# Causal attention over token-id counts, projection, normalisation and a ternary linear layer

A Trainium2 kernel in raw Bass, and a series of changes to it. Each change is traced through the code, then its result is given.

The kernel normalises a small table of T rows, projects it to queries, keys and values, and builds causal counts of each id for the 128-token tiles. After a setup phase every engine runs `body(p)` over pairs of tiles, with 12 slots per pair, one for each group of up to three heads in each tile. In a slot pe writes scores into one of the two `sc` banks, ACT takes exponentials into `W`, Pool or DVE weights them by the counts into `WC`, pe transposes them into one of the two `ring` banks, and ACT copies that bank into `WT` for the attention matmuls. Later slots carry the projection, the normalisation and the ternary layer through the `tl` banks, and SP stores the rows. All order between engines comes from explicit semaphores, and in `body` most of their expected values are computed from the pair and slot numbers.

## The inputs

The reference program's inputs, by name, type and shape:

~~~text
x: int32 [4, 1024]
L0_tok_catid_time_matrix: float32 [168, 512]
L0_attn_Wq: float32 [512, 512]
L0_attn_Wk: float32 [512, 512]
L0_attn_Wv: float32 [512, 512]
L0_attn_Wp: float32 [512, 512]
L0_ffn_weight: float32 [512, 512]
L0_ffn_bias: float32 [512]
~~~

## The kernel

This version passes the check below. Parts that the changes do not touch are left out, as marked.

~~~python
from contextlib import ExitStack
import concourse.bass as bass
from concourse import mybir
ALU = mybir.AluOpType
ACT = mybir.ActivationFunctionType
AX = mybir.AxisListType
F32 = mybir.dt.float32
F16 = mybir.dt.float16
BF16 = mybir.dt.bfloat16
I32 = mybir.dt.int32
U32 = mybir.dt.uint32
ABSMAX = bass.bass_isa.ReduceOp.absmax
RADD = bass.bass_isa.ReduceOp.add
P = 128
LN_EPS = 1e-5
QUANT_EPS = 1e-10
NEG = -1e30
EXPONENT = 0x7F800000
X_SCALE = 1024.0
def lm_tower_kernel(nc, ids, table, wq_t, wk_t, wv_t, wp_t, wf_t, bias, out, probs_dram):
    B, S = ids.shape
    T, D = table.shape
    H = 16
    HD = D // H
    TB = T - P
    NT = B * S // P
    TPB = S // P
    PAIRS = NT // 2
    KC = D // P
    HG = 3
    NG = -(-H // HG)
    SLOTS = 2 * NG
    UH = 4
    GU = H // UH
    heads = [list(range(HG * g, min(HG * g + HG, H))) for g in range(NG)]
    HB0 = HG * (NG // 2)
    V1 = HD + 1
    LW, LT, LA = 1, 3, 4
    O_AT = (LA + NG - 1, LA + NG + 1)
    OT_AT = O_AT[1] + 1
    OL_AT = OT_AT + 1
    H_AT = {OL_AT + 1: range(0, 6), OL_AT + 2: range(6, 12)}
    N_AT = OL_AT + 3
    ST_AT = N_AT + 1
    XN_AT = ST_AT + 1
    XT_AT = XN_AT + 1
    XL_AT = XT_AT + 1
    Y_AT = {XL_AT + 1: range(0, 2), XL_AT + 2: range(2, 8)}
    B_AT = XL_AT + 1
    OUT_AT = XL_AT + 3
    BY_DVE = (5,)
    WP_AT, WF_AT = (0, 6), (0, 8)
    MASK_AT = ((1, 0), (1, 2), (2, 0))
    KLO_BY_POOL = [(2, 2), (2, 3), (3, 0), (3, 1), (3, 2), (3, 3)]
    COUNTS_AHEAD = 12
    G_AT = (7, 10, 11, 11)
    PEELED = 3
    INV_SQRT = float(HD) ** -0.5
    ctx = ExitStack()
    with ctx:
        def sb(name, shape, dt):
            return ctx.enter_context(nc.sbuf_tensor(name, shape, dt))
        def sem(name):
            return ctx.enter_context(nc.semaphore(name))
        def pb(name):
            return ctx.enter_context(nc.psum_tensor(name, [P, 512], F32))
# ... lines 67 to 121 left out
        NW, NWT = 3, 3
# ... lines 123 to 126 left out
        W = sb("W", [P, NW, HG, T], F32)
        WC = sb("WC", [P, NW, HG * T], F32)
        WT = sb("WT", [P, NWT, 4, P], F32)
# ... lines 130 to 154 left out
        s_qs, s_qhi, s_qlo = (sem(n) for n in ("qs_set", "qhi_set", "qlo_set"))
        s_ks, s_khi, s_klo, s_kst, s_kst_pool = (sem(n) for n in ("ks_set", "khi_set", "klo_set", "kstack_in", "kstack_in_by_pool"))
        s_va, s_vb, s_vrest = (sem(n) for n in ("va_set", "vb_set", "vrest_in"))
        s_wphi, s_wplo = (sem(n) for n in ("wphi_set", "wplo_set"))
        s_wabs, s_wsum, s_thr, s_wneg, s_wtern = (sem(n) for n in ("wabs_set", "wsum_set", "thr_set", "wneg_set", "wtern_set"))
        s_ohrow, s_ohcol, s_ohsum, s_cnt_ps, s_cnt, s_mask = (sem(n) for n in ("ohrow_set", "ohcol_set", "ohsum_set", "count_psum", "count_set", "mask_set"))
        s_ring_zero, s_ring_in, s_ring_out = sem("ring_zero"), sem("ring_filled"), sem("ring_evacuated")
        s_score, s_nb, s_e = (sem(n) for n in ("scores_ready", "shift_ready", "exp_ready"))
        s_wpool, s_wdve = sem("weighted_by_pool"), sem("weighted_by_dve")
        s_q4 = [sem(f"q4_in{u}") for u in range(GU)]
        s_av, s_now, s_mnow = sem("attended"), sem("count_now_set"), sem("mask_now_set")
        s_rden, s_o, s_ot, s_ohi, s_olo = (sem(n) for n in ("rden_set", "o_ready", "oT_psum", "ohi_ready", "olo_ready"))
        s_h, s_h2, s_st, s_mv, s_vs, s_rstd, s_h2b = (sem(n) for n in ("h_psum", "h2_ready", "stats_ready", "meanvar_ready", "varscaled", "rstd_ready", "h2b_ready"))
# ... lines 168 to 171 left out
        ids_flat = ids.rearrange("b s -> (b s)")
        def known(p):
            return p.__class__ is int
        def group_behind(p, j, lag):
            back = (j - lag) // SLOTS
            q, jj = p + back, (j - lag) % SLOTS
            if known(p) and not 0 <= q < PAIRS:
                return None
            return q, jj
        def tile_behind(p, j, at):
            if (j - at) % NG:
                return None
            d = (j - at) // NG
            q, s = p + d // 2, d % 2
            if known(p) and not 0 <= q < PAIRS:
                return None
            return q, s
        def gkey(p, j, more=0):
            return p * SLOTS + (j + more)
        def nkey(p, s, more=0):
            return p * 2 + (s + more)
        def wait(eng, s, value):
            if not known(value) or value > 0:
                eng.wait_ge(s, value)
        assert all(G_AT[u] > NG + (UH * u + UH - 1) // HG - 1 for u in range(GU))
        def units_after(j):
            return [u for u in range(GU) if G_AT[u] == j]
        def by_dve(jj):
            return jj % NG in BY_DVE
        DVE_SLOTS = [jj for jj in range(SLOTS) if by_dve(jj)]
        POOL_SLOTS = [jj for jj in range(SLOTS) if not by_dve(jj)]
        def wait_weighted(eng, q, jj):
            if by_dve(jj):
                eng.wait_ge(s_wdve, (q * len(DVE_SLOTS) + (DVE_SLOTS.index(jj) + 1)) * 2)
            else:
                eng.wait_ge(s_wpool, (q * len(POOL_SLOTS) + (POOL_SLOTS.index(jj) + 1)) * 2)
# ... lines 208 to 211 left out
        PER_PAIR = len(uses)
        def ring_index(p, kind, i):
            if known(p) and p < 0:
                return i
            at = uses.index((kind, i))
            if known(p) and p >= PAIRS - 1:
                lost = (GU if p == PAIRS else 0) + sum(k == "g" for k, _ in uses[:at]) * (p == PAIRS - 1)
                return GU - LT + PER_PAIR * p + at - lost
            return p * PER_PAIR + (GU - LT + at)
        def ring_bank(kind, i):
            return (GU - LT + uses.index((kind, i))) % 2
        def ring_of_group(p, j):
            return ring_index(p + (j + LT) // SLOTS, "t", (j + LT) % SLOTS)
        assert PER_PAIR % 2 == 0
        def bank_at(p, kind, i):
            if known(p):
                return ring[ring_index(p, kind, i) % 2]
            return ring[ring_bank(kind, i)]
        def weight(eng, ops, q, jj, c, done):
            n = len(heads[jj % NG])
            eng.wait_ge(s_e, gkey(q, jj, 1))
            if not known(q) or gkey(q, jj) >= NW:
                eng.wait_ge(s_ring_in, ring_of_group(q + (jj - NW) // SLOTS, (jj - NW) % SLOTS) + 1)
            w = W[:, jj % NW, 0:n, :]
            wide = WC[:, jj % NW, 0:n * P].rearrange("p (a t) -> p a t", a=n)
            rest = WC[:, jj % NW, n * P:n * T].rearrange("p (a t) -> p a t", a=n)
            ops.tensor_tensor(wide, w[:, :, 0:P], c[:, :, 0:P].to_broadcast([P, n, P]), ALU.mult).then_inc(done, 1)
            ops.tensor_tensor(rest, w[:, :, P:T], c[:, :, P:T].to_broadcast([P, n, TB]), ALU.mult).then_inc(done, 1)
        block = ctx.enter_context(nc.Block())
        @block.sync
        def _(sp):
            sp.dma_start(tbl[:, 0, :], table[0:P, :]).then_inc(s_tbl, 16)
            sp.dma_start(tbl[0:TB, 1, :], table[P:T, :]).then_inc(s_tbl, 16)
            sp.dma_start(ids_col[:], ids_flat.rearrange("(n p) -> p n", p=P), allow_slow_non_contiguous=True).then_inc(s_ids_col, 16)
            sp.dma_start(wk[:], wk_t.rearrange("(c p) n -> p c n", p=P)).then_inc(s_wk, 16)
            sp.dma_start(ids_row[:], ids_flat.rearrange("(a n) -> a n", a=1).to_broadcast([P, B * S])).then_inc(s_ids_row, 16)
            sp.dma_start(wq[:], wq_t.rearrange("(c p) n -> p c n", p=P)).then_inc(s_wq, 16)
            sp.dma_start(wv[:], wv_t.rearrange("(c p) n -> p c n", p=P)).then_inc(s_wv, 16)
            sp.wait_ge(s_probs, 2)
            sp.dma_start(probs_rows[0:P, :], probs[:, 0, :]).then_inc(s_pdram, 16)
            sp.dma_start(probs_rows[P:T, :], probs[0:TB, 1, :]).then_inc(s_pdram, 16)
            sp.dma_start(wp[:], wp_t.rearrange("(c p) n -> p c n", p=P)).then_inc(s_wp, 16)
            sp.dma_start(wf[:], wf_t.rearrange("(c p) n -> p c n", p=P)).then_inc(s_wf, 16)
            sp.dma_start(bias_b[:], bias.rearrange("(a d) -> a d", a=1).to_broadcast([P, D])).then_inc(s_bias, 16)
            sp.wait_ge(s_khi, 1)
            for r in (0, 1):
                for a in range(4):
                    sp.dma_start(kstack[HD * r:HD * r + HD, a::4, :], khi[HD * a:HD * a + HD, :, :]).then_inc(s_kst, 16)
            sp.wait_ge(s_klo, 1)
            for r in (2, 3):
                for a in range(4):
                    if (r, a) not in KLO_BY_POOL:
                        sp.dma_start(kstack[HD * r:HD * r + HD, a::4, :], klo[HD * a:HD * a + HD, :, :]).then_inc(s_kst, 16)
            sp.wait_ge(s_vb, 2)
            sp.wait_ge(s_zero, 2)
            for a in range(HG):
                n = len(range(a, H, HG))
                sp.dma_start(v_rest[TB * a:TB * a + TB, 0:n, V1 * a:V1 * a + V1], v_b[:, a::HG, :]).then_inc(s_vrest, 16)
            def spread(p, u):
                for odd in range(2):
                    for half in range(2):
                        sp.dma_start(q4[64 * half:64 * half + 64, UH * u + odd:UH * u + UH:2, :],
                                     qx[64 * odd:64 * odd + 64, u, :, :]).then_inc(s_q4[u], 16)
            for u in range(GU):
                sp.wait_ge(s_ring_out, u + 1)
                spread(0, u)
            def body(p):
                for j in range(SLOTS):
                    if not known(p) or p < PAIRS - 1:
                        for u in units_after(j):
                            sp.wait_ge(s_ring_out, ring_index(p, "g", u) + 1)
                            spread(p, u)
                    if (t := tile_behind(p, j, OUT_AT)) is not None:
                        q, s = t
                        sp.wait_ge(s_out, nkey(q, s, 1))
                        sp.dma_start(out_rows[bass.ds(q * (2 * P) + s * P, P), :], y[:, s, :]).then_inc(s_store[s], 16)
            for p in range(PEELED):
                body(p)
            with sp.Fori(PEELED, PAIRS - 1) as p:
                body(p)
            body(PAIRS - 1)
            body(PAIRS)
            body(PAIRS + 1)
            for s in range(2):
                sp.wait_ge(s_store[s], 16 * PAIRS)
        @block.gpsimd
        def _(pool):
# ... lines 299 to 305 left out
            nc.gpsimd.memset(neg_half[:], -0.5).then_inc(s_const, 1)
            pool.wait_ge(s_const, 6)
            nc.gpsimd.affine_select(out=ident[:], in_=ident[:], compare_op=ALU.not_equal, fill=1.0, base=0,
                                    pattern=[[-1, P]], channel_multiplier=1).then_inc(s_const, 1)
# ... lines 310 to 313 left out
            nc.gpsimd.memset(ones16[:], 1.0).then_inc(s_const, 1)
            nc.gpsimd.memset(amax[:], 0.0).then_inc(s_zero, 1)
            nc.gpsimd.memset(v_rest[:], 0.0).then_inc(s_zero, 1)
            nc.gpsimd.memset(qstack[:, 1], 0.0).then_inc(s_zero, 1)
            pool.wait_ge(s_var0, 2)
            nc.gpsimd.tensor_tensor(rstd0[:, 0:1], var0[:, 0:1], neg_half[:, 0:1], ALU.pow).then_inc(s_rstd0, 1)
            nc.gpsimd.tensor_tensor(rstd0[0:TB, 1:2], var0[0:TB, 1:2], neg_half[0:TB, 0:1], ALU.pow).then_inc(s_rstd0, 1)
            pool.wait_ge(s_ids_col, 16)
            def fetch_ids(q, s):
                nc.gpsimd.tensor_copy(prow_id[:, s:s + 1], ids_col[:, bass.ds(q * 2 + s, 1)]).then_inc(s_pid, 1)
            def fetch(s):
                nc.gpsimd.indirect_dma_start(
                    prow[:, s, :], None, probs_rows[:, :],
                    bass.IndirectOffsetOnAxis(prow_id[:, s:s + 1].bitcast(U32), 0)).then_inc(s_prow[s], 16)
            for s in range(2):
                fetch_ids(0, s)
            pool.wait_ge(s_pdram, 32)
            pool.wait_ge(s_pid, 2)
            for s in range(2):
                fetch(s)
            def reduce_amax(w0, w1):
                nc.gpsimd.partition_all_reduce(gmax[:, w0:w1, :].rearrange("p a b -> p (a b)"),
                                               amax[:, w0:w1, :].rearrange("p a b -> p (a b)"), P, ABSMAX).then_inc(s_gmax, 1)
            pool.wait_ge(s_amax, 5)
            reduce_amax(0, 2)
            pool.wait_ge(s_klo, 1)
            for i, (r, a) in enumerate(KLO_BY_POOL):
                if i == len(KLO_BY_POOL) // 2:
                    pool.wait_ge(s_amax, 7)
                    reduce_amax(2, 4)
                nc.gpsimd.dma_start(kstack[HD * r:HD * r + HD, a::4, :], klo[HD * a:HD * a + HD, :, :]).then_inc(s_kst_pool, 16)
            pool.wait_ge(s_wabs, 1)
            nc.gpsimd.partition_all_reduce(wsum[:], wabs[:], P, RADD).then_inc(s_wsum, 1)
            pool.wait_ge(s_cnt, NT)
            pool.wait_ge(s_bias, 16)
            def body(p):
                for j in range(SLOTS):
                    if (t := group_behind(p, j, LW)) is not None and not by_dve(j - LW):
                        q, jj = t
                        if jj % NG == 0:
                            pool.wait_ge(s_now, nkey(q, jj // NG, 1))
                        weight(pool, nc.gpsimd, q, jj, count_now[:, jj // NG:jj // NG + 1, :], s_wpool)
                    if (t := tile_behind(p, j, ST_AT)) is not None:
                        q, s = t
                        pool.wait_ge(s_vs, nkey(q, s, 1))
                        wait(pool, s_xn, nkey(q, s, -1))
                        nc.gpsimd.tensor_tensor(rstd[:, s:s + 1], vs[:, s:s + 1], neg_half[:, 0:1],
                                                ALU.pow).then_inc(s_rstd, 1)
                    if (t := tile_behind(p, j, B_AT)) is not None:
                        q, s = t
                        more = not known(q) or q < PAIRS - 1
                        pool.wait_ge(s_h2, nkey(q, s, 1))
                        if more:
                            fetch_ids(q + 1, s)
                        wait(pool, s_out, nkey(q, s, -1))
                        if more:
                            pool.wait_ge(s_pid, nkey(q, s, 3))
                        nc.gpsimd.tensor_tensor(h2b[:, s, :], h2[:, s, :], bias_b[:], ALU.add).then_inc(s_h2b, 1)
                        if more:
                            fetch(s)
# ... lines 374 to 381 left out
        def _(act):
            for c, n in ((0, P), (1, TB)):
                act.wait_ge(s_nmax, c + 1)
                nc.scalar.activation(probs[0:n, c, :], tbl[0:n, c, :], ACT.Exp, bias=nmax[0:n, c:c + 1],
                                     accum_out=esum[0:n, c:c + 1]).then_inc(s_exp0, 1)
            for half in range(2):
                act.wait_ge(s_lntt_ps, half + 1)
                nc.scalar.copy(lnt_t[:, 2 * half:2 * half + 2, :],
                               tl[half][:, 0:2 * T].rearrange("p (c t) -> p c t", t=T)).then_inc(s_lntt, 1)
            def evacuate_counts(e):
                act.wait_ge(s_cnt_ps, e + 1)
                for b in range(2):
                    nc.scalar.copy(count[:, (2 * (e % 2) + b) * TPB + e // 2, :],
                                   tl[e % 2][:, b * T:b * T + T]).then_inc(s_cnt, 1)
            for e in range(COUNTS_AHEAD):
                evacuate_counts(e)
            act.wait_ge(s_zero, 3)
            for kc, n in ((0, P), (1, TB)):
                act.wait_ge(s_qs, kc + 1)
                src = qs[0:n, kc, :].rearrange("p (h d) -> p h d", h=H)
                nc.scalar.copy(qstack[0:n, kc, :, 0, :], src).then_inc(s_qhi, 1)
            act.wait_ge(s_ks, 2)
            nc.scalar.copy(khi[:], ks[:]).then_inc(s_khi, 1)
            for e in range(COUNTS_AHEAD, 2 * TPB):
                evacuate_counts(e)
            def evacuate_gather(u, bank):
                nc.scalar.copy(qx[:, u, :, :], bank[:].rearrange("p (v i) -> p v i", v=2)).then_inc(s_ring_out, 1)
            for u in range(GU):
                act.wait_ge(s_ring_in, u + 1)
                evacuate_gather(u, sc[u % 2])
            act.wait_ge(s_wf, 16)
            act.wait_ge(s_ohrow, 2)
            nc.scalar.activation(ids_row[:, 0:KC * D].bitcast(F32), wf[:].rearrange("p c n -> p (c n)"), ACT.Abs,
                                 accum_out=wabs[:]).then_inc(s_wabs, 1)
            act.wait_ge(s_up, 2)
            act.wait_ge(s_wabs, 1)
            nc.scalar.activation(wp_hi, wp[:], ACT.Copy, scale=up[:, 3:4]).then_inc(s_wphi, 1)
            def body(p):
                for j in range(SLOTS):
                    if (t := group_behind(p, j, LT)) is not None:
                        q, jj = t
                        act.wait_ge(s_ring_in, ring_index(p, "t", j) + 1)
                        wait(act, s_av, gkey(q, jj, 1 - NWT))
                        used = (HG + 1 if len(heads[jj % NG]) == HG else 2) * P
                        nc.scalar.copy(WT[:, jj % NWT, 0:used // P, :], bank_at(p, "t", j)[:, 0:used].rearrange(
                            "p (a i) -> p a i", i=P)).then_inc(s_ring_out, 1)
                    if not known(p) or p < PAIRS - 1:
                        for u in units_after(j):
                            act.wait_ge(s_ring_in, ring_index(p, "g", u) + 1)
                            act.wait_ge(s_q4[u], p * 64 + 64)
                            evacuate_gather(u, bank_at(p, "g", u))
                    if group_behind(p, j, 0) is not None:
                        n = len(heads[j % NG])
                        act.wait_ge(s_nb, gkey(p, j, 1))
                        if not known(p) or gkey(p, j) >= NW:
                            wait_weighted(act, p + (j - NW) // SLOTS, (j - NW) % SLOTS)
                        for a in range(n):
                            ex = nc.scalar.activation(W[:, j % NW, a, :], sc[j % 2][:, a * T:a * T + T], ACT.Exp,
                                                      bias=nb[:, j % 4, a:a + 1], scale=-1.0)
                        ex.then_inc(s_e, 1)
                    if (t := tile_behind(p, j, OT_AT)) is not None:
                        q, s = t
                        act.wait_ge(s_ot, nkey(q, s, 1))
                        wait(act, s_h, nkey(q, s, -1))
                        nc.scalar.copy(o_hi[:, s], tl[s][:].rearrange("p (c i) -> p c i", c=KC)).then_inc(s_ohi, 1)
                    if (t := tile_behind(p, j, XT_AT)) is not None:
                        q, s = t
                        act.wait_ge(s_xt, nkey(q, s, 1))
                        wait(act, s_y, nkey(q, s, -1))
                        nc.scalar.copy(x_hi[:, s], tl[s][:].rearrange("p (c i) -> p c i", c=KC)).then_inc(s_xhi, 1)
            for p in range(PEELED):
                body(p)
            with act.Fori(PEELED, PAIRS - 1) as p:
                body(p)
            body(PAIRS - 1)
            body(PAIRS)
            body(PAIRS + 1)
        @block.vector
        def _(dve):
            nc.vector.memset(ring[1][:], 0.0).then_inc(s_ring_zero, 1)
            dve.wait_ge(s_tbl, 32)
            for c, n in ((0, P), (1, TB)):
                nc.vector.tensor_reduce(nmax[0:n, c:c + 1], tbl[0:n, c, :], AX.X, ALU.max,
                                        negate=True).then_inc(s_nmax, 1)
            for c, n in ((0, P), (1, TB)):
                dve.wait_ge(s_exp0, c + 1)
# ... lines 468 to 480 left out
            def one_hot(b):
                nc.vector.tensor_tensor(
                    oh_col[:, b], ids_col[:, b * TPB:(b + 1) * TPB].unsqueeze(2).to_broadcast([P, TPB, T]),
                    id_free[:].unsqueeze(1).to_broadcast([P, TPB, T]), ALU.is_equal).then_inc(s_ohcol, 1)
            one_hot(0)
            for c, n in ((0, P), (1, TB)):
# ... lines 487 to 513 left out
            def scale_up(i, w0, w1):
                dve.wait_ge(s_gmax, i + 1)
                nc.vector.tensor_reduce(kmax[:, w0:w1], gmax[:, w0:w1, :], AX.X, ALU.max).then_inc(s_kmax, 1)
                dve.wait_ge(s_kmax, 4 * i + 1)
                nc.vector.tensor_scalar(kmag[:, w0:w1], kmax[:, w0:w1], 1e-18, None, ALU.max).then_inc(s_kmax, 1)
                dve.wait_ge(s_kmax, 4 * i + 2)
                nc.vector.tensor_scalar(power[:, w0:w1].bitcast(U32), kmag[:, w0:w1].bitcast(U32), EXPONENT, None,
                                        ALU.bitwise_and).then_inc(s_kmax, 1)
                nc.vector.tensor_scalar(upinv[:, w0:w1].bitcast(U32), kmag[:, w0:w1].bitcast(U32), EXPONENT, EXPONENT,
                                        ALU.bitwise_and, ALU.bitwise_xor).then_inc(s_kmax, 1)
                dve.wait_ge(s_kmax, 4 * i + 4)
                nc.vector.tensor_scalar(up[:, w0:w1], upinv[:, w0:w1], 4096.0, None, ALU.mult).then_inc(s_up, 1)
# ... lines 526 to 530 left out
            for kc, n in ((0, P), (1, TB)):
                nc.vector.tensor_scalar(qs[0:n, kc, :], sc[kc][0:n, :], up[0:n, 0:1], None, ALU.mult).then_inc(s_qs, 1)
            for c in range(2):
                nc.vector.tensor_scalar(ks[:, 2 * c:2 * c + 2, :].rearrange("p c t -> p (c t)"), av[c][:, 0:2 * T],
                                        up[:, 1:2], None, ALU.mult).then_inc(s_ks, 1)
            for kc, n in ((0, P), (1, TB)):
                dve.wait_ge(s_qs, kc + 1)
                dve.wait_ge(s_qhi, kc + 1)
                nc.vector.tensor_tensor(qstack[0:n, kc, :, 1, :], qs[0:n, kc, :].rearrange("p (h d) -> p h d", h=H),
                                        qstack[0:n, kc, :, 0, :], ALU.subtract).then_inc(s_qlo, 1)
            dve.wait_ge(s_khi, 1)
            dve.wait_ge(s_ks, 2)
            nc.vector.tensor_tensor(klo[:], ks[:], khi[:], ALU.subtract).then_inc(s_klo, 1)
            for c, n in ((0, P), (1, TB)):
                dve.wait_ge(s_v_ps, c + 1)
                nc.vector.tensor_reduce(amax[0:n, 2, c:c + 1], ring[c][0:n, :], AX.X, ALU.max,
                                        apply_absolute_value=True).then_inc(s_amax, 1)
            scale_up(1, 2, 4)
            dve.wait_ge(s_up, 2)
            nc.vector.tensor_scalar(v_b[:, :, 0:HD], ring[1][0:TB, :].rearrange("p (h d) -> p h d", h=H), up[0:TB, 2:3],
                                    None, ALU.mult).then_inc(s_vb, 1)
            nc.vector.memset(v_b[:, :, HD:V1], 1.0).then_inc(s_vb, 1)
            nc.vector.tensor_scalar(v_a[:, :, 0:HD], ring[0][:].rearrange("p (h d) -> p h d", h=H), up[:, 2:3],
                                    None, ALU.mult).then_inc(s_va, 1)
            nc.vector.memset(v_a[:, :, HD:V1], 1.0).then_inc(s_va, 1)
            dve.wait_ge(s_cnt, NT)
            def make_mask(b):
                h = slice(b * TPB, (b + 1) * TPB)
                nc.vector.tensor_scalar(mask[:, h, :], count[:, h, :], 0.0, NEG, ALU.is_equal, ALU.mult).then_inc(s_mask, 1)
            make_mask(0)
            def prepare_wp():
                nc.vector.tensor_tensor(downs[:, 1:2], power[:, 2:3], power[:, 3:4], ALU.mult).then_inc(s_downs, 1)
                dve.wait_ge(s_downs, 2)
                nc.vector.tensor_scalar(down[:, 1:2], downs[:, 1:2], 2.0 ** -26, None, ALU.mult).then_inc(s_down, 1)
                dve.wait_ge(s_wphi, 1)
                nc.vector.scalar_tensor_tensor(out=wp_lo.rearrange("p c n -> p (c n)"),
                                               in0=wp[:].rearrange("p c n -> p (c n)"), scalar=up[:, 3:4],
                                               in1=wp_hi.rearrange("p c n -> p (c n)"), op0=ALU.mult,
                                               op1=ALU.subtract).then_inc(s_wplo, 1)
            def prepare_wf():
                dve.wait_ge(s_wsum, 1)
                nc.vector.tensor_scalar(thr[:, 0:1], wsum[:], 1.0 / (D * D), None, ALU.mult).then_inc(s_thr, 1)
                dve.wait_ge(s_thr, 1)
                nc.vector.tensor_scalar(thr[:, 1:2], thr[:, 0:1], QUANT_EPS, 0.5, ALU.add, ALU.mult).then_inc(s_thr, 1)
                nc.vector.tensor_scalar(thr[:, 3:4], thr[:, 0:1], 1.0 / X_SCALE, None, ALU.mult).then_inc(s_thr, 1)
                dve.wait_ge(s_thr, 3)
                nc.vector.tensor_scalar(thr[:, 2:3], thr[:, 1:2], -1.0, None, ALU.mult).then_inc(s_thr, 1)
                dve.wait_ge(s_thr, 4)
                nc.vector.tensor_scalar(wneg, wf[:], thr[:, 2:3], None, ALU.is_lt).then_inc(s_wneg, 1)
                dve.wait_ge(s_wneg, 1)
                nc.vector.scalar_tensor_tensor(out=wtern.rearrange("p c n -> p (c n)"),
                                               in0=wf[:].rearrange("p c n -> p (c n)"), scalar=thr[:, 1:2],
                                               in1=wneg.rearrange("p c n -> p (c n)"), op0=ALU.is_gt,
                                               op1=ALU.subtract).then_inc(s_wtern, 1)
            dve.wait_ge(s_down, 1)
            scores_out = dve.alloc_register("scores_out")
            def copy_mask(q, s):
                nc.vector.tensor_copy(mask_now[:, s % 2:s % 2 + 1, :],
                                      mask[:, bass.ds(q * 2 + s, 1), :]).then_inc(s_mnow, 1)
# ... lines 590 to 592 left out
            def body(p):
                for j in range(SLOTS):
                    if group_behind(p, j, 0) is not None:
                        n = len(heads[j % NG])
                        if j % NG == 0:
                            wait(dve, s_mnow, nkey(p, j // NG, 1))
                        if known(p):
                            dve.wait_ge(s_score, gkey(p, j, 1))
                        else:
                            dve.reg_add(scores_out, scores_out, 1)
# ... lines 603 to 609 left out
                        mx.then_inc(s_nb, 1)
                    if known(p) and (p, j) == WP_AT:
                        prepare_wp()
                    if known(p) and (p, j) == WF_AT:
                        prepare_wf()
                    if known(p) and (p, j) in MASK_AT:
                        make_mask(MASK_AT.index((p, j)) + 1)
                    if j % NG == NG - 2 and group_behind(p, j, -2) is not None:
                        copy_mask(p, j // NG + 1)
                    if j % NG == 0 and group_behind(p, j, 0) is not None:
                        if not known(p) or p > 0:
                            q, jj = p - 1, j + NG - 1
                            wait_weighted(dve, q, jj)
                        nc.vector.tensor_copy(count_now[:, j // NG:j // NG + 1, :],
                                              count[:, bass.ds(p * 2 + j // NG, 1), :]).then_inc(s_now, 1)
                    if (t := group_behind(p, j, LW)) is not None and by_dve(j - LW):
                        q, jj = t
                        weight(dve, nc.vector, q, jj, count[:, bass.ds(q * 2 + jj // NG, 1), :], s_wdve)
                    for b, (h0, h1) in enumerate(((0, HB0), (HB0, H))):
                        if (t := tile_behind(p, j, O_AT[b])) is not None:
                            q, s = t
                            last = NG // 2 - 1 if b == 0 else NG - 1
                            dve.wait_ge(s_av, gkey(q, NG * s + last, 1))
                            a = av[b][:, 0:(h1 - h0) * V1].rearrange("p (h d) -> p h d", d=V1)
                            nc.vector.reciprocal(rden[:, s, h0:h1].unsqueeze(2), a[:, :, HD:V1]).then_inc(s_rden, 1)
                            dve.wait_ge(s_rden, nkey(q, s) * 2 + (b + 1))
                            wait(dve, s_ot, nkey(q, s, -1))
                            nc.vector.tensor_tensor(
                                o32[:, s, HD * h0:HD * h1].rearrange("p (h d) -> p h d", d=HD), a[:, :, 0:HD],
                                rden[:, s, h0:h1].unsqueeze(2).to_broadcast([P, h1 - h0, HD]), ALU.mult).then_inc(s_o, 1)
                    if (t := tile_behind(p, j, OL_AT)) is not None:
                        q, s = t
                        dve.wait_ge(s_ohi, nkey(q, s, 1))
                        wait(dve, s_h, nkey(q, s, -1))
                        nc.vector.tensor_tensor(o_lo[:, s], tl[s][:].rearrange("p (c i) -> p c i", c=KC), o_hi[:, s],
                                                ALU.subtract).then_inc(s_olo, 1)
# ... lines 646 to 677 left out
                    if (t := tile_behind(p, j, OUT_AT)) is not None:
                        q, s = t
                        dve.wait_ge(s_y, nkey(q, s, 1))
                        dve.wait_ge(s_h2b, nkey(q, s, 1))
                        wait(dve, s_store[s], q * 16)
                        nc.vector.scalar_tensor_tensor(out=y[:, s, :], in0=tl[s][:], scalar=thr[:, 3:4],
                                                       in1=h2b[:, s, :], op0=ALU.mult, op1=ALU.add).then_inc(s_out, 1)
# ... lines 685 to 693 left out
        def _(pe):
            pe.wait_ge(s_const, 10)
            pe.wait_ge(s_lnt, 2)
            for half in range(2):
                for c in range(2):
                    cc = 2 * half + c
                    nc.tensor.transpose(tl[half][:, c * T:c * T + P], lnt[:, 0, cc * P:cc * P + P], ident[:])
                    mm = nc.tensor.transpose(tl[half][:, c * T + P:c * T + T], lnt[0:TB, 1, cc * P:cc * P + P],
                                             ident[0:TB, 0:TB])
                mm.then_inc(s_lntt_ps, 1)
            done_counts = iter(range(2 * TPB))
            def counts(n):
                for _ in range(n):
                    e = next(done_counts)
                    c, b2 = e // 2, e % 2
                    if e == 0:
                        pe.wait_ge(s_ohcol, B)
                    if c:
                        pe.wait_ge(s_ohsum, c)
                    if e == 0:
                        pe.wait_ge(s_lntt, 2)
                    wait(pe, s_cnt, 2 * (e - 1))
                    bank = tl[e % 2][:, 0:2 * T].rearrange("p (b t) -> p b t", b=2)
                    mm = nc.tensor.matmul(bank, tri[:], oh_col[:, 2 * b2:2 * b2 + 2, c, :], start=True, stop=(c == 0))
                    if c:
                        mm = nc.tensor.matmul(bank, ones16[:], oh_sum[:, 2 * b2:2 * b2 + 2, c, :],
                                              start=False, stop=True)
                    mm.then_inc(s_cnt_ps, 1)
            pe.wait_ge(s_lntt, 2)
            pe.wait_ge(s_wk, 16)
            for g in range(KC):
                for c in range(KC):
                    mm = nc.tensor.matmul(av[g // 2][:, (g % 2) * T:(g % 2) * T + T], wk[:, c, g * P:g * P + P],
                                          lnt_t[:, c, :], start=(c == 0), stop=(c == KC - 1), skip_group_check=True)
                if g % 2:
                    mm.then_inc(s_k_ps, 1)
            for w, loaded, banks, made in ((wq, s_wq, sc, s_q_ps), (wv, s_wv, ring, s_v_ps)):
                pe.wait_ge(loaded, 16)
                pe.wait_ge(s_ring_zero, 1)
                for kc, (t0, n) in enumerate(((0, P), (P, TB))):
                    for c in range(KC):
                        mm = nc.tensor.matmul(banks[kc][0:n, :], lnt_t[:, c, t0:t0 + n], w[:, c, :],
                                              start=(c == 0), stop=(c == KC - 1))
                        if c == KC - 1:
                            mm.then_inc(made, 1)
                        counts(1)
            def gather(pair, u, bank):
                for v in range(UH // 2):
                    for kc in range(2):
                        rhs = oh_row[:, kc, bass.ds(pair * (2 * P), 2 * P)]
                        mm = nc.tensor.matmul(bank[:, v * 2 * P:(v + 1) * 2 * P],
                                              qstack[:, kc, UH * u + 2 * v:UH * u + 2 * v + 2, :, :].rearrange(
                                                  "p h r d -> p (h r d)"), rhs, start=(kc == 0), stop=(kc == 1))
                mm.then_inc(s_ring_in, 1)
            pe.wait_ge(s_ohrow, 2)
            pe.wait_ge(s_qlo, 2)
            pe.wait_ge(s_qhi, 2)
            pe.wait_ge(s_zero, 3)
            for u in range(GU):
                wait(pe, s_ring_out, u - 1)
                gather(0, u, sc[u % 2])
            pe.wait_ge(s_ring_out, GU)
            pe.wait_ge(s_ks, 2)
            pe.wait_ge(s_kst, 16 * (16 - len(KLO_BY_POOL)))
            pe.wait_ge(s_kst_pool, 16 * len(KLO_BY_POOL))
            def scores(p, j):
                s, g = j // NG, j % NG
                n = len(heads[g])
                for u in sorted({heads[g][0] // UH, heads[g][-1] // UH}):
                    pe.wait_ge(s_q4[u], p * 64 + 64)
                wait(pe, s_e, gkey(p, j, -1))
                for a, h in enumerate(heads[g]):
                    mm = nc.tensor.matmul(sc[j % 2][:, a * T:a * T + T], q4[:, h, s * P:s * P + P], kstack[:, h, :],
                                          start=True, stop=True, skip_group_check=True)
                mm.then_inc(s_score, 1)
            def transposes(p, j):
                q, jj = group_behind(p, j, LT)
                n = len(heads[jj % NG])
                e = ring_index(p, "t", j)
                pe.wait_ge(s_ring_out, e - 1)
                if known(p) and gkey(q, jj) == 0:
                    pe.wait_ge(s_va, 2)
                wait_weighted(pe, q, jj)
                bank, w = bank_at(p, "t", j), WC[:, jj % NW, :]
                for a in range(n):
                    nc.tensor.transpose(bank[:, a * P:a * P + P], w[:, a * P:a * P + P], ident[:])
                nc.tensor.transpose(bank[0:n * TB, n * P:n * P + P], w[:, n * P:n * T], ident[:]).then_inc(s_ring_in, 1)
            def attend(q, jj):
                s, g = jj // NG, jj % NG
                n = len(heads[g])
                pe.wait_ge(s_ring_out, ring_of_group(q, jj) + 1)
                b = 0 if heads[g][0] < HB0 else 1
                if known(q) and gkey(q, jj) == 0:
                    pe.wait_ge(s_va, 2)
                    pe.wait_ge(s_vrest, 16 * HG)
                if heads[g][0] in (0, HB0):
                    wait(pe, s_o, nkey(q, s) * 2 + (b - 1))
                first = heads[g][0] in (0, HB0)
                for a, h in enumerate(heads[g]):
                    at = V1 * (h - HB0 * b)
                    nc.tensor.matmul(av[b][:, at:at + V1], WT[:, jj % NWT, a, :], v_a[:, h, :],
# ... lines 795 to 798 left out
            def turn(src, s):
                for c in range(KC):
                    mm = nc.tensor.transpose(tl[s][:, c * P:c * P + P], src[:, s, c * P:c * P + P], ident[:])
                return mm
            wp_passes = [(c, a, b) for c in range(KC) for a, b in ((o_hi, wp_hi), (o_hi, wp_lo), (o_lo, wp_hi))]
            wf_passes = [(c, a, wtern) for a in (x_hi, x_lo) for c in range(KC)]
            def project(s, passes, which):
                for i in which:
                    c, a, b = passes[i]
                    mm = nc.tensor.matmul(tl[s][:], a[:, s, c, :], b[:, c, :], start=(i == 0), stop=(i == len(passes) - 1))
                return mm
            def body(p):
                for j in range(SLOTS):
                    if group_behind(p, j, 0) is not None:
                        scores(p, j)
                    if group_behind(p, j, LT) is not None:
                        transposes(p, j)
                    if (t := group_behind(p, j, LA)) is not None:
                        attend(*t)
                    if not known(p) or p < PAIRS - 1:
                        for u in units_after(j):
                            pe.wait_ge(s_ring_out, ring_index(p, "g", u) - 1)
                            gather(p + 1, u, bank_at(p, "g", u))
                    if (t := tile_behind(p, j, OT_AT)) is not None:
                        q, s = t
                        pe.wait_ge(s_o, nkey(q, s) * 2 + 2)
                        wait(pe, s_out, nkey(q, s, -1))
                        turn(o32, s).then_inc(s_ot, 1)
                    for at, which in H_AT.items():
                        if (t := tile_behind(p, j, at)) is not None:
                            q, s = t
                            if which[0] == 0:
                                pe.wait_ge(s_olo, nkey(q, s, 1))
                                if known(q) and q == 0:
                                    pe.wait_ge(s_wplo, 1)
                            mm = project(s, wp_passes, which)
                            if which[-1] == len(wp_passes) - 1:
                                mm.then_inc(s_h, 1)
                    if (t := tile_behind(p, j, XT_AT)) is not None:
                        q, s = t
                        pe.wait_ge(s_xn, nkey(q, s, 1))
                        turn(xn, s).then_inc(s_xt, 1)
                    for at, which in Y_AT.items():
                        if (t := tile_behind(p, j, at)) is not None:
                            q, s = t
                            if which[0] == 0:
                                pe.wait_ge(s_xlo, nkey(q, s, 1))
                                if known(q) and q == 0:
                                    pe.wait_ge(s_wtern, 1)
                            mm = project(s, wf_passes, which)
                            if which[-1] == len(wf_passes) - 1:
                                mm.then_inc(s_y, 1)
# ... lines 851 to 857 left out
def kernel(x, L0_tok_catid_time_matrix, L0_attn_Wq, L0_attn_Wk, L0_attn_Wv, L0_attn_Wp, L0_ffn_weight, L0_ffn_bias):
# ... lines 859 to 872 left out
    args = [nc.dram_tensor(n, a.shape, mybir.dt.from_np(a.dtype), kind="ExternalInput").ap() for n, a in arrays.items()]
    shape = (*arrays["ids"].shape, arrays["table"].shape[1])
    out = nc.dram_tensor("out", shape, F32, kind="ExternalOutput").ap()
    scratch = nc.dram_tensor("probs_by_id", arrays["table"].shape, F32, kind="Internal").ap()
# ... lines 877 to 880 left out
~~~

## The check

Each version is built for the chip and then run in the instruction-level simulator with its race detector on. The run must end, and the outputs must be finite and agree with the reference within bounds. A version can fail by a data race (a PSUM bank conflict among them), a semaphore race, a deadlock, NaN or inf, wrong values, a read of memory that it has not written, or a refusal by the build. The simulator fills memory that was never written with NaN and refuses most reads of bytes that still belong to an earlier tile.

## Change 1, to the kernel above

~~~diff
--- before.py
+++ after.py
@@ -729,7 +729,6 @@
                     mm.then_inc(s_k_ps, 1)
             for w, loaded, banks, made in ((wq, s_wq, sc, s_q_ps), (wv, s_wv, ring, s_v_ps)):
                 pe.wait_ge(loaded, 16)
-                pe.wait_ge(s_ring_zero, 1)
                 for kc, (t0, n) in enumerate(((0, P), (P, TB))):
                     for c in range(KC):
                         mm = nc.tensor.matmul(banks[kc][0:n, :], lnt_t[:, c, t0:t0 + n], w[:, c, :],
@@ -749,13 +748,13 @@
             pe.wait_ge(s_qlo, 2)
             pe.wait_ge(s_qhi, 2)
             pe.wait_ge(s_zero, 3)
+            pe.wait_ge(s_va, 2)
             for u in range(GU):
                 wait(pe, s_ring_out, u - 1)
-                gather(0, u, sc[u % 2])
-            pe.wait_ge(s_ring_out, GU)
+                gather(0, u, ring[u % 2])
             pe.wait_ge(s_ks, 2)
-            pe.wait_ge(s_kst, 16 * (16 - len(KLO_BY_POOL)))
-            pe.wait_ge(s_kst_pool, 16 * len(KLO_BY_POOL))
+            pe.wait_ge(s_kst, 16 * 16)
+            pe.wait_ge(s_vrest, 16 * HG)
             def scores(p, j):
                 s, g = j // NG, j % NG
                 n = len(heads[g])
~~~

The change drops pe's wait on s_ring_zero, moves the first gathers from sc to ring behind a wait on s_va, removes the wait for GU on s_ring_out and the wait on s_kst_pool, raises the s_kst wait, and adds one on s_vrest. Two things are to be checked: whether evacuate_gather reads the bank that each first gather fills, and whether the DMAs that increment s_kst add up to 16 * 16.

pe fills the banks with `gather(0, u, ring[u % 2])`, and each call adds one to `s_ring_in`. ACT waits for `u + 1` and runs `evacuate_gather(u, sc[u % 2])`, which copies `bank[:]`, 128 partitions by 512 columns. Until then, in the printed lines, only the wq matmuls have written `sc`, through `banks[kc][0:n, :]`: 128 rows of `sc[0]` and TB rows of `sc[1]`. Three score blocks of T columns share one 512-column bank, so T is at most 170 and TB at most 42. For u = 0 ACT reads stale but written values. For u = 1 it reads rows TB to 127 of `sc[1]`, which nothing has written.

On `s_kst` SP puts 8 DMAs for r = 0 and 1, and for r = 2 and 3 it puts 8 less the six of `KLO_BY_POOL`. Ten DMAs bring 160, while pe waits for 256, so pe would park before `scores`. That wait stands behind the gathers, and gathers 0 and 1 need no `s_ring_out`, so ACT meets the unwritten rows of `sc[1]` first.

Verdict: it reads memory that it has not written, or goes out of bounds.

Result: the version read memory that it had not written, or went out of bounds.

~~~text
RuntimeError: Attempt to read data for psum tensor sc1 (id: 2) accessed memory that's partially uninitialized
~~~

## Change 2, to the kernel above

~~~diff
--- before.py
+++ after.py
@@ -158,7 +158,7 @@
         s_wphi, s_wplo = (sem(n) for n in ("wphi_set", "wplo_set"))
         s_wabs, s_wsum, s_thr, s_wneg, s_wtern = (sem(n) for n in ("wabs_set", "wsum_set", "thr_set", "wneg_set", "wtern_set"))
         s_ohrow, s_ohcol, s_ohsum, s_cnt_ps, s_cnt, s_mask = (sem(n) for n in ("ohrow_set", "ohcol_set", "ohsum_set", "count_psum", "count_set", "mask_set"))
-        s_ring_zero, s_ring_in, s_ring_out = sem("ring_zero"), sem("ring_filled"), sem("ring_evacuated")
+        s_ring_in, s_ring_out = sem("ring_filled"), sem("ring_evacuated")
         s_score, s_nb, s_e = (sem(n) for n in ("scores_ready", "shift_ready", "exp_ready"))
         s_wpool, s_wdve = sem("weighted_by_pool"), sem("weighted_by_dve")
         s_q4 = [sem(f"q4_in{u}") for u in range(GU)]
@@ -439,16 +439,6 @@
                             ex = nc.scalar.activation(W[:, j % NW, a, :], sc[j % 2][:, a * T:a * T + T], ACT.Exp,
                                                       bias=nb[:, j % 4, a:a + 1], scale=-1.0)
                         ex.then_inc(s_e, 1)
-                    if (t := tile_behind(p, j, OT_AT)) is not None:
-                        q, s = t
-                        act.wait_ge(s_ot, nkey(q, s, 1))
-                        wait(act, s_h, nkey(q, s, -1))
-                        nc.scalar.copy(o_hi[:, s], tl[s][:].rearrange("p (c i) -> p c i", c=KC)).then_inc(s_ohi, 1)
-                    if (t := tile_behind(p, j, XT_AT)) is not None:
-                        q, s = t
-                        act.wait_ge(s_xt, nkey(q, s, 1))
-                        wait(act, s_y, nkey(q, s, -1))
-                        nc.scalar.copy(x_hi[:, s], tl[s][:].rearrange("p (c i) -> p c i", c=KC)).then_inc(s_xhi, 1)
             for p in range(PEELED):
                 body(p)
             with act.Fori(PEELED, PAIRS - 1) as p:
@@ -458,7 +448,6 @@
             body(PAIRS + 1)
         @block.vector
         def _(dve):
-            nc.vector.memset(ring[1][:], 0.0).then_inc(s_ring_zero, 1)
             dve.wait_ge(s_tbl, 32)
             for c, n in ((0, P), (1, TB)):
                 nc.vector.tensor_reduce(nmax[0:n, c:c + 1], tbl[0:n, c, :], AX.X, ALU.max,
@@ -729,7 +718,6 @@
                     mm.then_inc(s_k_ps, 1)
             for w, loaded, banks, made in ((wq, s_wq, sc, s_q_ps), (wv, s_wv, ring, s_v_ps)):
                 pe.wait_ge(loaded, 16)
-                pe.wait_ge(s_ring_zero, 1)
                 for kc, (t0, n) in enumerate(((0, P), (P, TB))):
                     for c in range(KC):
                         mm = nc.tensor.matmul(banks[kc][0:n, :], lnt_t[:, c, t0:t0 + n], w[:, c, :],
~~~

The change removes the semaphore s_ring_zero with the memset of ring[1] and the wait on it, and removes the ACT copies that write o_hi and x_hi. Two things are to be checked: whether every byte of ring[1] that ACT copies into WT has been written, and whether s_ohi and s_xhi reach every value that other engines wait for.

Without the memset, `ring[1]` is first written by the wv matmul with kc = 1, on rows 0 to TB - 1. The transposes of a three-head group then write columns 0 to 383 on all 128 rows, and `bank[0:n * TB, n * P:n * P + P]`, which is rows 0 to 3 * TB - 1 of columns 384 to 511. ACT copies `[:, 0:used]` with used = 512 on all 128 rows. Three blocks of T score columns fit in 512, so TB is at most 42 and 3 * TB at most 126. The last rows of columns 384 to 511 have no writer. Pair 0 has no gather before slot 7, so slots 3 to 6 alternate between the two banks and the copy from `ring[1]` falls among them.

`s_ohi` and `s_xhi` lose their only printed increments. DVE waits for `s_ohi` at `OL_AT` = 13, which is pair 1, slot 1, and would park there. ACT's copy of `ring[1]` stands in pair 0, so the unwritten rows are read before that.

Verdict: it reads memory that it has not written, or goes out of bounds.

Result: the version read memory that it had not written, or went out of bounds.

~~~text
RuntimeError: Attempt to read data for psum tensor ring1 (id: 4) accessed memory that's partially uninitialized
~~~

## Change 3, to the kernel above

~~~diff
--- before.py
+++ after.py
@@ -729,7 +729,6 @@
                     mm.then_inc(s_k_ps, 1)
             for w, loaded, banks, made in ((wq, s_wq, sc, s_q_ps), (wv, s_wv, ring, s_v_ps)):
                 pe.wait_ge(loaded, 16)
-                pe.wait_ge(s_ring_zero, 1)
                 for kc, (t0, n) in enumerate(((0, P), (P, TB))):
                     for c in range(KC):
                         mm = nc.tensor.matmul(banks[kc][0:n, :], lnt_t[:, c, t0:t0 + n], w[:, c, :],
~~~

The change removes pe's wait on s_ring_zero before the wq and wv matmuls and leaves the memset of ring[1] in place. Two things are to be checked: whether the memset of ring[1] is ordered before the first wv matmul into that bank by the waits that remain, and whether the rows of ring[1] from TB upward hold defined values when ACT first copies them into WT.

The memset of `ring[1]` is the first instruction of DVE's block, and the Trainium skill's PSUM page calls the VectorE queue strictly FIFO. `one_hot` runs on DVE behind it and adds one to `s_ohcol` per call. On pe, `counts(1)` follows the first wq matmul, and at `e == 0` it executes `pe.wait_ge(s_ohcol, B)`. Every wv matmul stands later in pe's program, so the memset is done before any of them, and pe is also ordered after its increment of `s_ring_zero`, on which no printed line waits any more. The one wq matmul before that wait writes only `sc`, which the memset does not touch.

The wv matmul with kc = 1 writes rows 0 to TB - 1 of `ring[1]`. A three-head group's transposes add columns 0 to 383 on all rows and rows 0 to 3 * TB - 1 of columns 384 to 511. Three score blocks of T columns fit in 512, so 3 * TB is at most 126. ACT copies all 128 rows, and in columns 384 to 511 the rows from 3 * TB to 127 hold the memset's zeros at the first copy. ACT's wait on `s_ring_in` follows pe, which follows `s_ohcol`, so the zeros are in place.

Verdict: it passes the check.

Result: the version passed the check.

## Change 4, on top of change 3

~~~diff
--- before.py
+++ after.py
@@ -36,8 +36,8 @@
     HB0 = HG * (NG // 2)
     V1 = HD + 1
     LW, LT, LA = 1, 3, 4
-    O_AT = (LA + NG - 1, LA + NG + 1)
-    OT_AT = O_AT[1] + 1
+    O_AT = (LA + NG - 1, LA + NG)
+    OT_AT = O_AT[1] + 2
     OL_AT = OT_AT + 1
     H_AT = {OL_AT + 1: range(0, 6), OL_AT + 2: range(6, 12)}
     N_AT = OL_AT + 3
@@ -50,10 +50,11 @@
     OUT_AT = XL_AT + 3
     BY_DVE = (5,)
     WP_AT, WF_AT = (0, 6), (0, 8)
+    COUNTS_BEFORE_Q = 10
     MASK_AT = ((1, 0), (1, 2), (2, 0))
     KLO_BY_POOL = [(2, 2), (2, 3), (3, 0), (3, 1), (3, 2), (3, 3)]
-    COUNTS_AHEAD = 12
-    G_AT = (7, 10, 11, 11)
+    COUNTS_AHEAD = 8
+    G_AT = (7, 8, 10, 11)
     PEELED = 3
     INV_SQRT = float(HD) ** -0.5
     ctx = ExitStack()
@@ -262,11 +263,6 @@
                 for a in range(4):
                     if (r, a) not in KLO_BY_POOL:
                         sp.dma_start(kstack[HD * r:HD * r + HD, a::4, :], klo[HD * a:HD * a + HD, :, :]).then_inc(s_kst, 16)
-            sp.wait_ge(s_vb, 2)
-            sp.wait_ge(s_zero, 2)
-            for a in range(HG):
-                n = len(range(a, H, HG))
-                sp.dma_start(v_rest[TB * a:TB * a + TB, 0:n, V1 * a:V1 * a + V1], v_b[:, a::HG, :]).then_inc(s_vrest, 16)
             def spread(p, u):
                 for odd in range(2):
                     for half in range(2):
@@ -275,6 +271,11 @@
             for u in range(GU):
                 sp.wait_ge(s_ring_out, u + 1)
                 spread(0, u)
+            sp.wait_ge(s_vb, 2)
+            sp.wait_ge(s_zero, 2)
+            for a in range(HG):
+                n = len(range(a, H, HG))
+                sp.dma_start(v_rest[TB * a:TB * a + TB, 0:n, V1 * a:V1 * a + V1], v_b[:, a::HG, :]).then_inc(s_vrest, 16)
             def body(p):
                 for j in range(SLOTS):
                     if not known(p) or p < PAIRS - 1:
@@ -337,14 +338,12 @@
             pool.wait_ge(s_amax, 5)
             reduce_amax(0, 2)
             pool.wait_ge(s_klo, 1)
-            for i, (r, a) in enumerate(KLO_BY_POOL):
-                if i == len(KLO_BY_POOL) // 2:
-                    pool.wait_ge(s_amax, 7)
-                    reduce_amax(2, 4)
+            for r, a in KLO_BY_POOL:
                 nc.gpsimd.dma_start(kstack[HD * r:HD * r + HD, a::4, :], klo[HD * a:HD * a + HD, :, :]).then_inc(s_kst_pool, 16)
+            pool.wait_ge(s_amax, 7)
+            reduce_amax(2, 4)
             pool.wait_ge(s_wabs, 1)
             nc.gpsimd.partition_all_reduce(wsum[:], wabs[:], P, RADD).then_inc(s_wsum, 1)
-            pool.wait_ge(s_cnt, NT)
             pool.wait_ge(s_bias, 16)
             def body(p):
                 for j in range(SLOTS):
@@ -409,6 +408,8 @@
             for u in range(GU):
                 act.wait_ge(s_ring_in, u + 1)
                 evacuate_gather(u, sc[u % 2])
+            for e in range(COUNTS_BEFORE_Q, 2 * TPB):
+                evacuate_counts(e)
             act.wait_ge(s_wf, 16)
             act.wait_ge(s_ohrow, 2)
             nc.scalar.activation(ids_row[:, 0:KC * D].bitcast(F32), wf[:].rearrange("p c n -> p (c n)"), ACT.Abs,
@@ -553,7 +554,7 @@
             nc.vector.tensor_scalar(v_a[:, :, 0:HD], ring[0][:].rearrange("p (h d) -> p h d", h=H), up[:, 2:3],
                                     None, ALU.mult).then_inc(s_va, 1)
             nc.vector.memset(v_a[:, :, HD:V1], 1.0).then_inc(s_va, 1)
-            dve.wait_ge(s_cnt, NT)
+            dve.wait_ge(s_cnt, 2 * TPB)
             def make_mask(b):
                 h = slice(b * TPB, (b + 1) * TPB)
                 nc.vector.tensor_scalar(mask[:, h, :], count[:, h, :], 0.0, NEG, ALU.is_equal, ALU.mult).then_inc(s_mask, 1)
@@ -613,6 +614,8 @@
                     if known(p) and (p, j) == WF_AT:
                         prepare_wf()
                     if known(p) and (p, j) in MASK_AT:
+                        if MASK_AT[0] != (p, j):
+                            dve.wait_ge(s_cnt, NT)
                         make_mask(MASK_AT.index((p, j)) + 1)
                     if j % NG == NG - 2 and group_behind(p, j, -2) is not None:
                         copy_mask(p, j // NG + 1)
@@ -705,7 +708,7 @@
             def counts(n):
                 for _ in range(n):
                     e = next(done_counts)
-                    c, b2 = e // 2, e % 2
+                    b2, c = divmod(e, TPB)
                     if e == 0:
                         pe.wait_ge(s_ohcol, B)
                     if c:
@@ -727,15 +730,20 @@
                                           lnt_t[:, c, :], start=(c == 0), stop=(c == KC - 1), skip_group_check=True)
                 if g % 2:
                     mm.then_inc(s_k_ps, 1)
-            for w, loaded, banks, made in ((wq, s_wq, sc, s_q_ps), (wv, s_wv, ring, s_v_ps)):
-                pe.wait_ge(loaded, 16)
-                for kc, (t0, n) in enumerate(((0, P), (P, TB))):
-                    for c in range(KC):
-                        mm = nc.tensor.matmul(banks[kc][0:n, :], lnt_t[:, c, t0:t0 + n], w[:, c, :],
-                                              start=(c == 0), stop=(c == KC - 1))
-                        if c == KC - 1:
-                            mm.then_inc(made, 1)
-                        counts(1)
+            def by_id(w, banks, made, kc, counts_between):
+                t0, n = ((0, P), (P, TB))[kc]
+                for c in range(KC):
+                    mm = nc.tensor.matmul(banks[kc][0:n, :], lnt_t[:, c, t0:t0 + n], w[:, c, :],
+                                          start=(c == 0), stop=(c == KC - 1))
+                    if c == KC - 1:
+                        mm.then_inc(made, 1)
+                    counts(counts_between[c])
+            pe.wait_ge(s_wq, 16)
+            by_id(wq, sc, s_q_ps, 0, (1, 1, 1, 1))
+            by_id(wq, sc, s_q_ps, 1, (1, 1, 1, 1))
+            pe.wait_ge(s_wv, 16)
+            pe.wait_ge(s_ring_zero, 1)
+            by_id(wv, ring, s_v_ps, 0, (1, 1, 0, 0))
             def gather(pair, u, bank):
                 for v in range(UH // 2):
                     for kc in range(2):
@@ -751,6 +759,8 @@
             for u in range(GU):
                 wait(pe, s_ring_out, u - 1)
                 gather(0, u, sc[u % 2])
+            by_id(wv, ring, s_v_ps, 1, (1, 1, 1, 1))
+            counts(2)
             pe.wait_ge(s_ring_out, GU)
             pe.wait_ge(s_ks, 2)
             pe.wait_ge(s_kst, 16 * (16 - len(KLO_BY_POOL)))
~~~

The change reorders the count matmuls, the wv matmuls and the first gathers on pe, restores the s_ring_zero wait, and moves several evacuations, DMAs, reductions and pipeline slots. Two things are to be checked: whether evacuate_counts stores each result in the count slots of the b2 and c that counts used, and whether ACT's waits on s_cnt_ps and pe's waits on s_ring_out can all be met.

`counts` now takes `b2, c = divmod(e, TPB)` with TPB = 8, since the 2 * TPB counts are issued as 4 + 4 + 2 + 4 + 2, while `evacuate_counts` stores at `(2 * (e % 2) + b) * TPB + e // 2`. For e = 1 pe computes b2 = 0, c = 1, which belongs in slots 1 and 9, and ACT stores it in slots 16 and 24. The counts are wrong, but these wrong counts would be seen only in outputs, after the program has ended.

pe issues counts 0 to 7 among the wq matmuls, 8 and 9 in the first wv call, then the gathers, and counts 10 to 15 only behind them. ACT evacuates 0 to 7, then runs `for e in range(COUNTS_AHEAD, 2 * TPB):`, which is 8 to 15, ahead of its gather evacuations. At e = 10 ACT needs `s_cnt_ps` at 11, and pe has raised it to 10. pe passes gathers 0 and 1 and at u = 2 needs `s_ring_out` at 1. Its first increment comes from `evacuate_gather(0, ...)`, behind ACT's parked wait. Neither can move, and DVE stays waiting for the second `s_v_ps`, whose matmuls stand behind the gathers.

Verdict: it deadlocks.

Result: the version deadlocked.

~~~text
DeadlockException: Deadlock detected!
simulate(): machine quiescent with 52 timeline(s) still parked — deadlock:
  core 0 I-1582: parked on SemWait { wait: SyncWait { sync_type: semaphore, id: 124, ant_name: Some("v_psum"), wait_mode: sem_ge_imm, wait_value: Some(2), wait_reg: None }, receive_overhead_ns: 7 }
  core 0 I-1584: parked on DeviceAcquire { device: Engine { engine: DVE, component: WAIT_STAGE }, role: OTHER, parts: DeviceParts { mask: 65535, mode: 0 } }
  core 0 I-1586: parked on DeviceAcquire { device: Engine { engine: DVE, component: WAIT_STAGE }, role: OTHER, parts: DeviceParts { mask: 65535, mode: 0 } }
  core 0 I-1588: parked on DeviceAcquire { device: Engine { engine: DVE, component: WAIT_STAGE }, role: OTHER, parts: DeviceParts { mask: 65535, mode: 0 } }
[cut]
~~~
